# A change to a kernel

A Trainium2 kernel in Tile. Each change is traced through the code before it is run; then its result is given, and at the end why.

## The inputs

From the reference program:

~~~python
kernel_name = 'mk_conv_preact_d2_conv_nhwc128_61e03d'
~~~

The reference program's inputs, by name, type and shape:

~~~text
x: float32 [32, 56, 56, 128]
L0_conv_rpb_table: float32 [169, 4]
L0_conv_w_qkv: float32 [384, 128]
L0_conv_w_proj: float32 [128, 128]
L0_conv_b_proj: float32 [128]
L1_conv_w0: float32 [128, 128, 32]
L1_conv_w1: float32 [128, 128, 32]
L1_conv_W1: float32 [128, 512]
L1_conv_b1: float32 [512]
L1_conv_W2: float32 [512, 128]
L1_conv_b2: float32 [128]
~~~

## The kernel

This version passes the check below.

~~~python
from contextlib import ExitStack
import numpy as np
import concourse.bass as bass
import concourse.tile as tile
from concourse import mybir
from concourse._compat import with_exitstack
F32 = mybir.dt.float32
AF = mybir.ActivationFunctionType
ALU = mybir.AluOpType
AX = mybir.AxisListType
P = 128
S = 56
C = 128
WS = 7
SS = 3
NH = 4
HD = C // NH
WT = WS * WS
NWR = S // WS
RT = WS * S
NT = S * S
NM = 32
FF = 512
NF = FF // P
TC = 2 * S
NCH = NT // TC
NG = NT // (8 * S)
GT = 8 * S
NL = 4 * S
JP = 64
HB = 512
HALVES = (slice(0, P // 2), slice(P // 2, P))
LINE = (slice(0, S), slice(JP, JP + S))
SQRT_S = float(np.sqrt(float(S)))
QS = HD ** (-0.5)
FF_GROUPS = (HB, HB, HB, HB, HB, 320, 256)
FF_AT = (8, 9, 10, 12, 13, 14, 15)
KB = 32
CONV_BEGIN = NWR + 3
@with_exitstack
def swin_fourier_kernel(
    ctx: ExitStack,
    tc: tile.TileContext,
    x: bass.AP,
    rpb_rev: bass.AP,
    w_qkv_t: bass.AP,
    w_proj_t: bass.AP,
    b_proj: bass.AP,
    w0: bass.AP,
    w1: bass.AP,
    W1: bass.AP,
    b1: bass.AP,
    W2: bass.AP,
    b2: bass.AP,
    shift_mask: bass.AP,
    group_avg: bass.AP,
    dct: bass.AP,
    idct_w: bass.AP,
    idct_h: bass.AP,
    out: bass.AP,
):
    nc = tc.nc
    NB = x.shape[0]
    const = ctx.enter_context(tc.tile_pool(name="const", bufs=1))
    big = ctx.enter_context(tc.tile_pool(name="big", bufs=1))
    work = ctx.enter_context(tc.tile_pool(name="work", bufs=2))
    small = ctx.enter_context(tc.tile_pool(name="small", bufs=2))
    psum = ctx.enter_context(tc.tile_pool(name="psum", bufs=2, space=bass.MemoryType.PSUM))
    dram = ctx.enter_context(tc.tile_pool(name="dram", bufs=2, space=bass.MemoryType.DRAM))
    def bank(tag, bufs):
        return psum.tile([P, HB], F32, tag=tag, name=tag, bufs=bufs)
    def attn_bank():
        return bank("pa", 4)
    def conv_bank():
        return bank("pc", 4)
    def chunks_of(t, b, n0, n1):
        tok = t[b].rearrange("h w c -> (h w) c")
        wrap = (S - SS) // 2
        def rows(a, e, t0):
            part = tok[t0 : t0 + (e - a) * TC].rearrange("(n r p) c -> r p n c", r=2, p=S)
            for r, ps in enumerate(LINE):
                yield a, e, ps, part[r]
        if n0 < wrap:
            e = min(n1, wrap)
            yield from rows(n0, e, SS * S + n0 * TC)
        if n0 <= wrap < n1:
            yield wrap, wrap + 1, LINE[0], t[b, S - 1].unsqueeze(1)
            yield wrap, wrap + 1, LINE[1], t[b, 0].unsqueeze(1)
        if n1 > wrap + 1:
            a = max(n0, wrap + 1)
            yield from rows(a, n1, (2 * a + SS) % S * S)
    def halved(dst, lhsT, rhs, start=True, stop=True):
        for p in range(0, dst.shape[0], P // 2):
            ps = slice(p, min(p + P // 2, dst.shape[0]))
            nc.tensor.matmul(dst[ps], lhsT=lhsT[:, ps], rhs=rhs, start=start, stop=stop)
    def load_tokens(im, i):
        n0, n1 = WS * i // 2, WS * (i + 1) // 2
        t = xr_sb[i % 2]
        for a, e, p, src in chunks_of(x, im.b, n0, n1):
            nc.sync.dma_start(t[p, a - n0 : e - n0], src)
        im.xr[i] = t
    def add_bias(im, i):
        n = WS * (i + 1) // 2 - WS * i // 2
        piece = im.xr[i][:, :n]
        nc.gpsimd.tensor_tensor(
            piece, piece, bproj.unsqueeze(1).to_broadcast([P, n, C]), ALU.add
        )
    HW = S // 2
    y_of = [big.tile([P, NM * S + JP - S], F32, tag=f"y{k}", name=f"y{k}") for k in range(2)]
    def load_quarter(b, k, u):
        if b:
            t = work.tile([P, HW, KB], F32, tag="xin", name="xin", bufs=1)
        elif u:
            t = others[k]
        else:
            t = y_of[k][:, : S * KB].rearrange("p (w c) -> p w c", w=S)
            others.append(t[:, HW:])
            t = t[:, :HW]
        rows = slice(k * (S - KB), k * (S - KB) + KB)
        for cb in range(C // KB):
            cs = slice(cb * KB, (cb + 1) * KB)
            queue = nc.scalar if b == 0 and cb % 2 else nc.sync
            queue.dma_start(t[cs], x[b, rows, u * HW : (u + 1) * HW, cs])
        return t
    xins, others = {}, []
    for k in range(2):
        for u in range(2):
            xins[0, k, u] = load_quarter(0, k, u)
    x1 = big.tile([P, NCH, C], F32, tag="x1", name="x1")
    xr_sb = [big.tile([P, 4, C], F32, tag=f"xr{i}", name=f"xr{i}") for i in range(2)]
    oT_sb = [big.tile([P, 2 * RT + JP - S], F32, tag=f"oT{i}", name=f"oT{i}") for i in range(2)]
    for t in xr_sb:
        nc.gpsimd.memset(t, 0.0)
    for t in oT_sb:
        nc.gpsimd.memset(t[:, 2 * RT :], 0.0)
    for t in y_of:
        nc.gpsimd.memset(t[:, NM * S :], 0.0)
    valid = const.tile([P, 1], F32, tag="valid", name="valid")
    nc.gpsimd.memset(valid, 0.0)
    for ps in LINE:
        nc.gpsimd.memset(valid[ps], 1.0)
    FIRST = ("wqkv", "bproj")
    def const_load(shape, src, name):
        t = const.tile(shape, F32, tag=name, name=name)
        (nc.scalar if name in FIRST else nc.sync).dma_start(t, src)
        return t
    wqkv = const_load([P, 3 * C], w_qkv_t, "wqkv")
    wproj = const_load([P, C], w_proj_t, "wproj")
    bproj = const_load([P, C], b_proj.partition_broadcast(P), "bproj")
    rpb = work.tile([P, 4, C], F32, tag="zT", name="rpb").rearrange("p n c -> p (n c)")
    rpb = rpb[:, : NH * WT].rearrange("p (h y x) -> p h y x", h=NH, y=WS)
    nc.vector.memset(rpb, 0.0)
    span = 2 * WS - 1
    with nc.allow_non_contiguous_dma(reason="relative position bias, once"):
        cols = work.tile([P, 4, C], F32, tag="zT", name="rpb_cols").rearrange("p n c -> p (n c)")
        cols = cols[:WS, : NH * span * WS].rearrange("p (h y x) -> p h y x", h=NH, y=span)
        for ix in range(WS):
            src = bass.AP(
                rpb_rev.tensor, rpb_rev.offset + WS - 1 - ix, [[span, NH * span], [1, WS]]
            )
            nc.gpsimd.dma_start(
                cols[ix : ix + 1].rearrange("p h y x -> p (h y) x"), src.unsqueeze(0)
            )
        for iy in range(WS):
            nc.gpsimd.dma_start(
                rpb[iy * WS : (iy + 1) * WS], cols[:, :, WS - 1 - iy : span - iy]
            )
    nc.gpsimd.dma_start(rpb[JP : JP + WT], rpb[0:WT])
    mask_sb = work.tile([P, 4, C], F32, tag="res", name="mask").rearrange("p n c -> p (n c)")
    mask_sb = mask_sb[:, : 4 * WT].rearrange("p (r k j) -> p r k j", r=2, k=2)
    nc.vector.memset(mask_sb, 0.0)
    for hh in range(2):
        rows = slice(hh * JP, hh * JP + WT)
        for k, src in enumerate((shift_mask[:, 0, 0:WT], shift_mask[:, 2, JP : JP + WT])):
            nc.gpsimd.dma_start(mask_sb[rows, :, k], src.rearrange("r p j -> p r j"))
    NP = NWR // 2
    bm = const.tile([P, 2, 2, NP, 2, WT], F32, tag="bm", name="bm")
    nc.gpsimd.memset(bm, 0.0)
    rpb_f = rpb.rearrange("p (t u) y x -> p t u (y x)", u=2)
    def bias_and_mask(engine, r, t, half):
        rows = slice(half * JP, half * JP + WT)
        for k, p0, p1 in ((0, 0, NP - half), (1, NP - half, NP)):
            for p in range(p0, p1):
                engine.tensor_tensor(
                    bm[rows, r, t, p],
                    rpb_f[rows, t],
                    mask_sb[rows, r, k].unsqueeze(1).to_broadcast([WT, 2, WT]),
                    ALU.add,
                )
    with nc.allow_non_contiguous_dma(reason="constant, once"):
        every = group_avg.rearrange("p (g c) -> p g c", c=4)[:, :, 0]
        gavg = const_load([P, C // 4], every, "gavg")
    dct_w = const.tile([P, NM, 2], F32, tag="dct_w", name="dct_w")
    dct_h = const.tile([P, NM, 2], F32, tag="dct_h", name="dct_h")
    dct_k = dct.rearrange("p (k q) -> p k q", q=2)
    for ps in LINE:
        r = ps.start
        nc.sync.dma_start(dct_w[ps], dct_k[:S])
        nc.sync.dma_start(dct_h[r : r + S - SS], dct_k[SS:S])
        nc.sync.dma_start(dct_h[r + S - SS : r + S], dct_k[:SS])
    idctw = const.tile([P, 2 * S], F32, tag="idctw", name="idctw")
    idcth = const.tile([P, S, 2], F32, tag="idcth", name="idcth")
    def back_weights(li):
        if li == 0:
            nc.gpsimd.memset(idctw, 0.0)
            nc.gpsimd.memset(idcth, 0.0)
        with nc.allow_non_contiguous_dma(reason="constant, once"):
            for blk in range(4 * li, 4 * li + 4):
                ls = slice(blk * NM // 2, (blk + 1) * NM // 2)
                modes = slice(blk // 2 * NM + blk % 2, (blk // 2 + 1) * NM, 2)
                nc.sync.dma_start(idctw[ls], idct_w[modes, li * 2 * S : (li + 1) * 2 * S])
                src = idct_h.rearrange("p (h r) -> p h r", r=4)[modes, :, 2 * li : 2 * li + 2]
                nc.sync.dma_start(idcth[ls, : S - SS], src[:, SS:])
                nc.sync.dma_start(idcth[ls, S - SS :], src[:, :SS])
    w1sb = const.tile([P, NM, C], F32, tag="w1sb", name="w1sb")
    w0sb = const.tile([P, NM, C], F32, tag="w0sb", name="w0sb")
    def mix_weights(k):
        dst, src = ((w1sb, w1), (w0sb, w0))[k // 4]
        m = slice(k % 4 * NM // 4, (k % 4 + 1) * NM // 4)
        nc.scalar.dma_start(dst[:, m], src[:, m])
    wff1 = const.tile([P, FF], F32, tag="wff1", name="wff1")
    b1sb = const.tile([P, NF], F32, tag="b1sb", name="b1sb")
    wff2 = const.tile([P, NF, C], F32, tag="wff2", name="wff2")
    b2sb = const.tile([P, C], F32, tag="b2sb", name="b2sb")
    b2half = const.tile([P, JP], F32, tag="b2half", name="b2half")
    def ff_weights():
        nc.sync.dma_start(wff1, W1)
        nc.sync.dma_start(b1sb, b1.rearrange("(f p) -> p f", p=P))
        nc.sync.dma_start(wff2, W2.rearrange("(f p) o -> p f o", p=P))
        nc.sync.dma_start(b2sb, b2.partition_broadcast(P))
        for hs in HALVES:
            nc.sync.dma_start(b2half[hs], b2[hs].partition_broadcast(JP))
    mhalf = const.tile([P, 1], F32, tag="mhalf", name="mhalf")
    nc.gpsimd.memset(mhalf, -0.5)
    gmean = const.tile([P, JP], F32, tag="gmean", name="gmean")
    nc.gpsimd.memset(gmean, 0.0)
    for ps in LINE:
        nc.gpsimd.memset(gmean[ps], 1.0 / (4 * NT))
    k_sb = big.tile([P, 2, NWR, WT], F32, tag="k", name="k")
    heads = const.tile([P, 2], F32, tag="heads", name="heads")
    nc.vector.memset(heads, 0.0)
    for h in range(NH):
        nc.vector.memset(heads[h * HD : (h + 1) * HD, h % 2 : h % 2 + 1], 1.0)
    q_sb = big.tile([P, RT + JP - WT], F32, tag="q", name="q")
    nc.gpsimd.memset(q_sb, 0.0)
    v_sb = [big.tile([P, NP, C], F32, tag=f"v{i}", name=f"v{i}") for i in range(3)]
    a_sb = [big.tile([P, NH, NP, WT], F32, tag=f"a{i}", name=f"a{i}") for i in range(2)]
    def attn_buffer(r):
        return a_sb[r % 3 if r < CONV_BEGIN + 4 else r % 2]
    blocks = [
        big.tile([P, 2, NH * NP, KB], F32, tag=f"blocks{i}", name=f"blocks{i}") for i in range(2)
    ]
    for t in blocks:
        nc.gpsimd.memset(t, 0.0)
    class Image:
        pass
    def image_begin(b):
        im = Image()
        im.b = b
        im.half, im.xw, im.xr, im.eT = {}, {}, {}, {}
        return im
    ROWS = (KB, KB + SS)
    def turn_quarter(im, k, u):
        slot = WS * ROWS[k]
        if u == 0:
            im.half[k] = big.tile(
                [P, NWR * WS * ROWS[1] + JP - WT], F32, tag="xw", name="xw", bufs=3
            )
            nc.vector.memset(im.half[k][:, NWR * slot : NWR * slot + JP - WT], 0.0)
        slots = im.half[k][:, : NWR * slot].rearrange("p (j h s) -> p s j h", j=NWR, s=WS)
        slots = slots[:, :, :, :KB]
        xin = xins.pop((im.b, k, u)).rearrange("p (m s) c -> p s m c", s=WS)
        m0, m1 = u * NP, (u + 1) * NP
        nc.vector.transpose(slots[:, : WS - SS, m0:m1], xin[:, SS:])
        if u == 0:
            nc.vector.transpose(slots[:, WS - SS :, NWR - 1], xin[:, :SS, 0])
            nc.vector.transpose(slots[:, WS - SS :, : NP - 1], xin[:, :SS, 1:])
        else:
            nc.vector.transpose(slots[:, WS - SS :, m0 - 1 : m1 - 1], xin[:, :SS])
        im.first = (SS * WS, WS * WS)
        windows = im.half[k][:, : NWR * slot].rearrange("p (j t) -> p j t", j=NWR)
        for i in range(NP):
            t0 = im.first[k] + i * WT
            im.xw[NP * k + i] = windows[:, :, t0 : t0 + WT]
    def copy_wrap(im, copy):
        a, b = (
            t[:, : NWR * WS * n].rearrange("p (j h s) -> p j h s", j=NWR, s=WS)
            for t, n in zip((im.half[0], im.half[1]), ROWS)
        )
        copy(b[:, :, KB:], a[:, :, :SS])
    def row_stats(im, i):
        if i == 0:
            im.st = small.tile([P, NWR, 6], F32, tag="st0", name="st0", bufs=2)
        nc.vector.bn_stats(im.st[:, i], im.xw[i])
    stat = const.tile([P, C // 4], F32, tag="stat", name="stat")
    nc.vector.memset(stat, 0.0)
    def image_norm(im):
        GR = C // 16
        def average(out, src):
            sums = small.tile([P, GR], F32, tag="gsums", name="gsums", bufs=2)
            nc.vector.tensor_reduce(
                sums, src.rearrange("p (g c) -> p g c", c=4), axis=AX.X, op=ALU.add
            )
            nc.vector.tensor_scalar(
                out.rearrange("p (g c) -> p g c", c=4),
                sums.unsqueeze(2).to_broadcast([P, GR, 4]),
                0.25,
                None,
                ALU.mult,
            )
        nc.vector.bn_aggr(stat[:, 0:2], im.st)
        turned = small.tile([P, 32], F32, tag="turned", name="turned", bufs=2)
        nc.vector.transpose(turned, stat)
        mean = small.tile([P, 2, 32], F32, tag="gmeans", name="gmeans", bufs=1)
        average(mean[:, 0], turned)
        yield
        nc.vector.tensor_tensor(turned, turned, mean[:, 0], ALU.subtract)
        nc.vector.tensor_tensor(turned, turned, turned, ALU.mult)
        average(mean[:, 1], turned)
        back = small.tile([P, 2, 32], F32, tag="back", name="back", bufs=2)
        nc.vector.transpose(
            back.rearrange("p k c -> p (k c)"), mean.rearrange("p k c -> p (k c)")
        )
        gm = back[:, 0, 0:1]
        im.mean = small.tile([P, 1], F32, tag="mean0", name="mean0")
        nc.vector.tensor_scalar(im.mean, gm, -1.0, None, ALU.mult)
        ve = small.tile([P, 1], F32, tag="ve", name="ve")
        nc.vector.scalar_tensor_tensor(
            out=ve, in0=back[:, 0, 1:2], scalar=1e-5, in1=back[:, 1, 0:1], op0=ALU.add, op1=ALU.add
        )
        rstd = small.tile([P, 1], F32, tag="rstd0", name="rstd0")
        nc.gpsimd.tensor_tensor(rstd, ve, mhalf, ALU.pow)
        im.w = work.tile([P, 3 * C], F32, tag="wn", name="wn")
        im.bias = small.tile([P, 5], F32, tag="bqkv", name="bqkv")
        yield
        nb = small.tile([P, 1], F32, tag="nb0", name="nb0")
        nc.vector.scalar_tensor_tensor(
            out=nb, in0=gm, scalar=-1.0, in1=rstd, op0=ALU.mult, op1=ALU.mult
        )
        nc.scalar.mul(im.w, wqkv, rstd)
        yield
        pb = attn_bank()
        halved(pb[:, 0:1], wqkv[:, 2 * C :], nb)
        nc.vector.tensor_copy(im.bias[:, 2:3], pb[:, 0:1])
        yield
    def attn_qk(im, i):
        def product(part):
            p = attn_bank()
            w = im.w[:, part * C : (part + 1) * C]
            halved(p[:, :RT].rearrange("p (j t) -> p j t", t=WT), w, im.xw[i])
            if i == 0:
                halved(p[:, RT : RT + 1], w, im.mean)
            return p
        pq = product(0)
        if i == 0:
            nc.scalar.mul(im.bias[:, 0:1], pq[:, RT : RT + 1], QS)
        nc.scalar.activation(
            q_sb[:, :RT], pq[:, :RT], AF.Identity, bias=im.bias[:, 0:1], scale=QS
        )
        pk = product(1)
        if i == 0:
            for u in range(2):
                nc.scalar.mul(
                    im.bias[:, 3 + u : 4 + u], pk[:, RT : RT + 1], heads[:, u : u + 1]
                )
        for u in range(2):
            nc.scalar.activation(
                k_sb[:, u],
                pk[:, :RT].rearrange("p (w j) -> p w j", j=WT),
                AF.Identity,
                bias=im.bias[:, 3 + u : 4 + u],
                scale=heads[:, u : u + 1],
            )
    def attn_v(im, i, r):
        pv = attn_bank()
        for w in range(NWR):
            t0 = w * WS * ROWS[i // NP] + im.first[i // NP] + i % NP * WT
            nc.tensor.matmul(
                pv[HALVES[w % 2], w // 2 * C : (w // 2 + 1) * C],
                lhsT=im.half[i // NP][:, t0 : t0 + JP],
                rhs=im.w[:, 2 * C : 3 * C],
                start=True,
                stop=True,
            )
        nc.scalar.copy(v_sb[r % 3].rearrange("j p c -> j (p c)"), pv)
    def attn_scores(im, i, r):
        q, a = q_sb, attn_buffer(r)
        ps = [attn_bank(), attn_bank()]
        for pr in range(NP):
            for hp in range(2):
                cs = HALVES[hp]
                for e in range(2):
                    w = 2 * pr + e
                    nc.tensor.matmul(
                        ps[hp][HALVES[e], pr * 2 * WT : (pr + 1) * 2 * WT],
                        lhsT=q[cs, w * WT : w * WT + JP],
                        rhs=k_sb[cs, :, w],
                        start=True,
                        stop=True,
                    )
        for hp in range(2):
            nc.vector.tensor_tensor(
                a[:, 2 * hp : 2 * hp + 2, :, 0:WT].rearrange("p u w j -> p w u j"),
                ps[hp][:, :RT].rearrange("p (w u j) -> p w u j", u=2, j=WT),
                bm[:, i // (NWR - 1), hp],
                ALU.add,
            )
    def attn_max(r):
        a3 = attn_buffer(r).rearrange("p t w j -> p (t w) j")
        mx = small.tile([P, 2 * NWR], F32, tag="mx", name="mx")
        nc.vector.tensor_reduce(mx, a3, axis=AX.X, op=ALU.max)
        nc.gpsimd.tensor_tensor(
            a3, a3, mx.unsqueeze(2).to_broadcast([P, 2 * NWR, WT]), ALU.subtract
        )
    def attn_exp(r):
        a2 = attn_buffer(r).rearrange("p t w j -> p (t w j)")
        nc.scalar.activation(a2, a2, AF.Exp)
    def attn_recip(r):
        a3 = attn_buffer(r).rearrange("p t w j -> p (t w) j")
        sm = small.tile([P, 2 * NWR], F32, tag="sm", name="sm")
        nc.vector.tensor_reduce(sm, a3, axis=AX.X, op=ALU.add)
        rs = small.tile([P, 2 * NWR], F32, tag="rs", name="rs")
        nc.vector.reciprocal(rs, sm)
        return rs
    def attn_divide(r, rs):
        a3 = attn_buffer(r).rearrange("p t w j -> p (t w) j")
        dst = blocks[r % 2]
        lo, hi = (slice(0, KB), slice(KB, JP)), (slice(JP, JP + KB), slice(JP + KB, P))
        halves = [(slice(0, P), slice(0, P), k, k) for k in range(2)]
        for a, b in (lo, hi):
            halves += [(a, b, 1, 0), (b, a, 0, 1)]
        for to, src, k, kb in halves:
            n = (KB, WT - KB)[kb]
            nc.gpsimd.tensor_tensor(
                dst[to, k, :, :n],
                a3[src, :, kb * KB : kb * KB + n],
                rs[src].unsqueeze(2).to_broadcast([src.stop - src.start, 2 * NWR, n]),
                ALU.mult,
            )
    def attn_transpose(im, i, r):
        eT = work.tile([P, NH * NP, JP], F32, tag="eT", name="eT")
        nc.vector.transpose(eT.rearrange("p t (k j) -> p k t j", k=2), blocks[r % 2])
        im.eT[i] = eT
    def attn_values(im, i, r):
        v = v_sb[r % 3]
        po = [attn_bank(), attn_bank()][::-1]
        HALF = RT // 2
        po4 = [p[:, :HALF].rearrange("p (r n s) -> p n r s", r=WS, s=WS) for p in po]
        eT = im.eT.pop(i)
        for pr in range(NP):
            for h in range(NH):
                for u in range(2):
                    ks = slice(u * JP, u * JP + WT)
                    nc.tensor.matmul(
                        po4[u][h * HD : (h + 1) * HD, pr],
                        lhsT=v[ks, pr, h * HD : (h + 1) * HD],
                        rhs=eT[ks, h * NP + pr, :WT],
                        start=True,
                        stop=True,
                    )
        if i % 2 == 0:
            im.oT = oT_sb[i // 2 % 2]
        oT = im.oT
        oTr = oT[:, i % 2 * RT : (i % 2 + 1) * RT].rearrange("p (r x) -> p r x", x=S)
        for u in range(2):
            src = po[u][:, :HALF].rearrange("p (r f x) -> p r f x", r=WS, f=NP)
            n = NP - u
            dst = bass.AP(
                oTr.tensor,
                oTr[:, :, SS + u * WS :].offset,
                [oTr.ap[0], [S, WS], [2 * WS, n], [1, WS]],
            )
            parts = [(dst, src[:, :, :n])]
            if u:
                parts += [
                    (oTr[:, :, S - WS + SS :], src[:, :, n, : WS - SS]),
                    (oTr[:, :, 0:SS], src[:, :, n, WS - SS :]),
                ]
            for d, f in parts:
                if u:
                    nc.vector.tensor_scalar(d, f, im.bias[:, 2:3], None, ALU.add)
                else:
                    nc.scalar.activation(d, f, AF.Identity, bias=im.bias[:, 2:3])
    def attn_project(im, i):
        if i == 0:
            im.scr = dram.tile([S, S, C], F32, tag="scr", name="scr", bufs=2)
        oT = im.oT
        n0, n1 = WS * i // 2, WS * (i + 1) // 2
        base = i // 2 * WS
        pp = attn_bank()
        for n in range(n0, n1):
            for r, hs in enumerate(HALVES):
                t0 = (n - base) * TC + r * S
                nc.tensor.matmul(
                    pp[hs, (n - n0) * C : (n - n0 + 1) * C],
                    lhsT=oT[:, t0 : t0 + JP],
                    rhs=wproj,
                    start=True,
                    stop=True,
                )
        piece = x1[:, n0:n1]
        nc.vector.tensor_tensor(
            piece,
            pp[:, : (n1 - n0) * C].rearrange("p (n c) -> p n c", c=C),
            im.xr[i][:, : n1 - n0],
            ALU.add,
        )
        dst = im.scr[2 * n0 : 2 * n1].rearrange("(n r) w c -> r w n c", r=2)
        for r, ps in enumerate(LINE):
            nc.sync.dma_start(dst[r], piece[ps])
    def attn_sums(im, i):
        n0, n1 = WS * i // 2, WS * (i + 1) // 2
        piece = x1[:, n0:n1]
        if i == 0:
            im.part = small.tile([P, 4, 2, C // 4], F32, tag="part", name="part", bufs=1)
            im.tot = small.tile([P, 2, C // 4], F32, tag="tot", name="tot")
        nc.vector.tensor_reduce(
            im.part[:, i % 4, 0],
            piece.rearrange("p n (g c) -> p g n c", c=4),
            axis=AX.XY,
            op=ALU.add,
        )
    def attn_squares(im, i):
        n0, n1 = WS * i // 2, WS * (i + 1) // 2
        piece = x1[:, n0:n1]
        sq = im.xr.pop(i)[:, : n1 - n0]
        nc.scalar.activation(sq, piece, AF.Square, scale=valid)
        nc.vector.tensor_reduce(
            im.part[:, i % 4, 1],
            sq.rearrange("p n (g c) -> p g n c", c=4),
            axis=AX.XY,
            op=ALU.add,
        )
    def add_sums(im, i):
        if i:
            nc.gpsimd.tensor_tensor(
                im.tot, im.part[:, 0] if i == 1 else im.tot, im.part[:, i % 4], ALU.add
            )
    def fourier_stats(im):
        pg = attn_bank()
        for k, t in enumerate((im.tot, im.part[:, (NWR - 1) % 4])):
            t = t.rearrange("p k g -> p (k g)")
            for hs in HALVES:
                nc.tensor.matmul(
                    pg[hs, : C // 2], lhsT=gmean, rhs=t, start=(k == 0), stop=(k == 1)
                )
        own = small.tile([P, 2, C // 4], F32, tag="own", name="own", bufs=1)
        nc.vector.scalar_tensor_tensor(
            out=own,
            in0=pg[:, : C // 2].rearrange("p (k g) -> p k g", k=2),
            scalar=4.0,
            in1=gavg.unsqueeze(1).to_broadcast([P, 2, C // 4]),
            op0=ALU.mult,
            op1=ALU.mult,
        )
        ms = small.tile([P, 2], F32, tag="ms", name="ms")
        nc.vector.tensor_reduce(ms, own, axis=AX.X, op=ALU.add)
        yield
        nvar = small.tile([P, 1], F32, tag="nm2", name="nm2")
        nc.vector.scalar_tensor_tensor(
            out=nvar,
            in0=ms[:, 0:1],
            scalar=ms[:, 0:1],
            in1=ms[:, 1:2],
            op0=ALU.mult,
            op1=ALU.subtract,
        )
        ve = small.tile([P, 1], F32, tag="ve1", name="ve1")
        nc.gpsimd.tensor_scalar(ve, nvar, -1.0, 1e-5, ALU.mult, ALU.add)
        rstd = small.tile([P, 1], F32, tag="rstd1", name="rstd1")
        nc.gpsimd.tensor_tensor(rstd, ve, mhalf, ALU.pow)
        im.rstd = rstd
        yield
        shift = small.tile([P, 1], F32, tag="shift", name="shift")
        nc.vector.scalar_tensor_tensor(
            out=shift, in0=ms[:, 0:1], scalar=-SQRT_S, in1=rstd, op0=ALU.mult, op1=ALU.mult
        )
        im.shift = shift
        yield
    CH = 7
    def transform(im, width, h):
        if width:
            toks = [x1[:, 2 * CH * h : 2 * CH * (h + 1)]]
        else:
            toks = [im.cols.pop(2 * h + j) for j in range(2)]
        dct_sb = (dct_w if width else dct_h)[:, :, 0]
        py = [conv_bank(), conv_bank()]
        at = 0
        for tok in toks:
            n = tok.shape[1] * KB
            for g in range(C // KB):
                cs = slice(g * KB, (g + 1) * KB)
                for r, ps in enumerate(LINE):
                    nc.tensor.matmul(
                        py[r][cs, at : at + n],
                        lhsT=dct_sb[ps],
                        rhs=tok[ps, :, cs],
                        start=True,
                        stop=True,
                    )
            at += n
        im.py[width, h] = py
    def turn_modes(im, width, h):
        im.modes[width, h] = []
        for p in im.py.pop((width, h)):
            t = work.tile([P, 4, C], F32, tag="z", name="modes", bufs=4)
            t = t.rearrange("p k c -> p (k c)")[:, : 2 * CH * KB]
            nc.vector.transpose(t, p[:, : 2 * CH * KB])
            im.modes[width, h].append(t)
    def scale_modes(im, width, h, r):
        y = y_of[width][:, : NM * S].rearrange("p (k h n r) -> p h r n k", k=NM, h=2, r=2)[:, h]
        t = im.modes[width, h][r]
        nc.scalar.mul(y[:, r], t.rearrange("p (n k) -> p n k", k=NM), im.rstd)
    def shift_modes(im, width):
        y = y_of[width][:, :S]
        nc.scalar.activation(y, y, AF.Identity, bias=im.shift)
    def load_columns(im, g):
        t = work.tile([P, CH, C], F32, tag="htok", name="htok", bufs=2)
        src = im.scr.rearrange("h (n r) c -> r h n c", r=2)
        for r, ps in enumerate(LINE):
            nc.sync.dma_start(t[ps], src[r, :, CH * g : CH * (g + 1)])
        im.cols[g] = t
    def mix(im, width, g):
        wmix = w0sb if width else w1sb
        y = y_of[width]
        if g == 0:
            im.zscr[width] = dram.tile([S, 2, NM // 2, C], F32, tag="zscr", name="zscr", bufs=3)
        pz = conv_bank()
        for c in range(4):
            for u in range(2):
                k = 8 * g + 2 * c + u
                nc.tensor.matmul(
                    pz[u * JP : (u + 1) * JP, c * C : (c + 1) * C],
                    lhsT=y[:, k * S : k * S + JP],
                    rhs=wmix[:, k],
                    start=True,
                    stop=True,
                )
        z = work.tile([P, 4, C], F32, tag="z", name="z", bufs=4)
        nc.scalar.copy(z.rearrange("p k c -> p (k c)"), pz)
        for u in range(2):
            nc.sync.dma_start(
                im.zscr[width][:, u, 4 * g : 4 * g + 4], z[u * JP : u * JP + S]
            )
    LINES = [(l, min(16, S - l)) for l in range(0, S, 16)]
    def load_modes(im, width, g):
        l0, n = LINES[g]
        zT = work.tile([P, 4, C], F32, tag="zT", name="zT", bufs=2)
        nc.sync.dma_start(
            zT[:, : n // 4],
            im.zscr[width][l0 : l0 + n].rearrange("(m r) u k c -> (r u k) m c", r=4),
        )
        im.zT[width, g] = zT
    def modes_back(im, width, g):
        if not width and g == 0:
            im.xf = big.tile([P, S, S], F32, tag="xf", name="xf", bufs=2)
        zT = im.zT.pop((width, g))
        idct = idctw if width else idcth.rearrange("p h r -> p (h r)")
        l0, n = LINES[g]
        nch = n // 4
        px = [conv_bank(), conv_bank()]
        for c in range(nch):
            for li, ls in enumerate(HALVES):
                for hs in HALVES:
                    nc.tensor.matmul(
                        px[li][hs, c * 2 * S : (c + 1) * 2 * S],
                        lhsT=zT[ls, c, hs],
                        rhs=idct[ls, :],
                        start=True,
                        stop=True,
                    )
        im.px[width, g] = px
    def fetch_back(im, width, g):
        l0, n = LINES[g]
        nch = n // 4
        px = im.px.pop((width, g))
        for li in range(2):
            src = px[li][:, : nch * 2 * S]
            if width:
                dst = im.xf[:, l0 : l0 + n].rearrange("p (c l r) w -> p l c (r w)", l=2, r=2)
                nc.vector.tensor_tensor(
                    dst[:, li], src.rearrange("p (c m) -> p c m", c=nch), dst[:, li], ALU.add
                )
            else:
                dst = im.xf[:, :, l0 : l0 + n].rearrange("p h (c l r) -> p l c h r", l=2, r=2)
                nc.scalar.copy(dst[:, li], src.rearrange("p (c h r) -> p c h r", c=nch, r=2))
    def ff_in(im, g):
        t0, n = sum(FF_GROUPS[:g]), FF_GROUPS[g]
        k, last = n // P, n % P
        xff = im.xf.rearrange("p r w -> p (r w)")
        scr_tok = im.scr.rearrange("h w c -> (h w) c")
        res = work.tile([P, 4, C], F32, tag="res", name="res")
        nc.sync.dma_start(
            res[:, :k], scr_tok[t0 : t0 + k * P].rearrange("(n p) c -> p n c", p=P)
        )
        if last:
            for hs in HALVES:
                nc.sync.dma_start(res[hs, k, :JP], scr_tok[t0 + k * P : t0 + n, hs])
        im.res = res
        im.hid = []
        for f in range(NF):
            ph = conv_bank()
            halved(ph[:, :n], wff1[:, f * P : (f + 1) * P], xff[:, t0 : t0 + n])
            hf = work.tile([P, HB], F32, tag="hid", name="hid", bufs=NF)
            nc.scalar.activation(hf[:, :n], ph[:, :n], AF.Relu, bias=b1sb[:, f : f + 1])
            im.hid.append(hf)
    def ff_bias(im, g):
        k, last = FF_GROUPS[g] // P, FF_GROUPS[g] % P
        nc.gpsimd.tensor_tensor(
            im.res[:, :k],
            im.res[:, :k],
            b2sb.unsqueeze(1).to_broadcast([P, k, C]),
            ALU.add,
        )
        if last:
            part = im.res[:, k, :JP]
            nc.gpsimd.tensor_tensor(part, part, b2half, ALU.add)
    def ff_out(im, g):
        t0, n = sum(FF_GROUPS[:g]), FF_GROUPS[g]
        k, last = n // P, n % P
        res = im.res
        out_tok = out[im.b].rearrange("h w c -> (h w) c")
        pf = conv_bank()
        for c in range(k):
            for f in range(NF):
                halved(
                    pf[:, c * C : (c + 1) * C],
                    im.hid[f][:, c * P : (c + 1) * P],
                    wff2[:, f],
                    start=(f == 0),
                    stop=(f == NF - 1),
                )
        if last:
            for f in range(NF):
                for hs in HALVES:
                    nc.tensor.matmul(
                        pf[hs, k * C : k * C + JP],
                        lhsT=im.hid[f][:, k * P : k * P + JP],
                        rhs=wff2[:, f, hs],
                        start=(f == 0),
                        stop=(f == NF - 1),
                    )
        alone = im.b == NB - 1 and g == len(FF_GROUPS) - 1
        parts = [(c, c + 1) for c in range(k)] if alone else [(0, k)]
        for c0, c1 in parts:
            nc.vector.tensor_tensor(
                res[:, c0:c1],
                pf[:, c0 * C : c1 * C].rearrange("p (n c) -> p n c", c=C),
                res[:, c0:c1],
                ALU.add,
            )
        if last:
            part = res[:, k, :JP]
            nc.vector.tensor_tensor(part, pf[:, k * C : k * C + JP], part, ALU.add)
        c = 0
        while c < k:
            o = t0 + c * P + SS * S
            if o < NT < o + P:
                nc.sync.dma_start(out_tok[o:NT], res[: NT - o, c])
                nc.sync.dma_start(out_tok[: o + P - NT], res[NT - o :, c])
                c += 1
                continue
            e = c + 1
            while not alone and e < k and (o >= NT or o + (e + 1 - c) * P <= NT):
                e += 1
            o %= NT
            nc.sync.dma_start(
                out_tok[o : o + (e - c) * P].rearrange("(n p) c -> p n c", p=P), res[:, c:e]
            )
            c = e
        if last:
            o = (t0 + k * P + SS * S) % NT
            for hs in HALVES:
                nc.sync.dma_start(out_tok[o : o + JP, hs], res[hs, k, :JP])
    images = {}
    def row(r):
        return (images[r // NWR], r % NWR) if 0 <= r < NB * NWR else (None, 0)
    def fourier(cycle):
        b, c = divmod(cycle - CONV_BEGIN, NWR)
        return [(images[b - k], c + k * NWR) for k in (1, 0) if 0 <= b - k < NB]
    def back_groups(c):
        if c in (5, 6, 7, 8):
            return [(c >= 7, (c + 1) % 2 * 2 + j) for j in range(2)]
        return []
    def load_back(cycle):
        for im, c in fourier(cycle):
            for width, g in back_groups(c):
                load_modes(im, width, g)
    def start_stats(im):
        im.stats = fourier_stats(im)
        im.cols, im.zT, im.zscr = {}, {}, {}
        im.py, im.modes, im.px = {}, {}, {}
        next(im.stats)
    def load_first(cycle):
        for im, c in fourier(cycle):
            if c == 0:
                load_columns(im, 0)
                load_columns(im, 1)
    def divide(cycle):
        if row(cycle - 1)[0]:
            attn_divide(cycle - 1, attn_recip(cycle - 1))
    def turn(cycle):
        im, i = row(cycle - 2)
        if im:
            attn_transpose(im, i, cycle - 2)
    def next_tokens(cycle):
        im, i = row(cycle - 2)
        if im:
            load_tokens(im, i)
    def tokens_bias(cycle):
        im, i = row(cycle - 3)
        if im:
            add_bias(im, i)
    def halves_first(cycle):
        begins = [im for im, c in fourier(cycle) if c == 0]
        last, j = row(cycle - 4)
        if cycle % NWR == NWR - 1:
            norm_step(cycle)
        tokens_bias(cycle)
        if cycle == CONV_BEGIN or (cycle - 1) % NWR not in EARLY:
            divide(cycle)
        if last and cycle > CONV_BEGIN:
            attn_sums(last, j)
        next_quarter(cycle)
        im, i = row(cycle)
        if im:
            attn_qk(im, i)
            if i == NWR - 2:
                wrap_rows(cycle)
        if last and cycle > CONV_BEGIN:
            attn_squares(last, j)
        next_tokens(cycle)
        if cycle % NWR == 0:
            norm_step(cycle)
        for im, c in fourier(cycle):
            if c in FF_AT:
                ff_in(im, FF_AT.index(c))
        for im in begins:
            start_stats(im)
    def behind_max(cycle):
        if cycle % NWR == NWR - 1:
            norm_step(cycle)
        turn(cycle)
        for im, c in fourier(cycle):
            if c == 0:
                next(im.stats, None)
            if c in FF_AT:
                ff_bias(im, FF_AT.index(c))
        last, j = row(cycle - 4)
        if last and j < NWR - 1:
            add_sums(last, j)
        next_groups(cycle)
    def has_ff(cycle):
        return any(c in FF_AT for _, c in fourier(cycle))
    def half_columns(cycle, rest=False):
        for im, c in fourier(cycle):
            if rest and c != 3:
                continue
            if c == 3:
                for g in range(2):
                    mix(im, False, g + 2 * rest)
            elif c in (4, 5):
                for g in (2 * c - 8, 2 * c - 7):
                    mix(im, True, g)
    def quarters(cycle):
        def back():
            for im, c in fourier(cycle):
                for j, (width, g) in enumerate(back_groups(c)):
                    modes_back(im, width, g)
                    if not (c == 8 and j):
                        fetch_back(im, width, g)
        if not has_ff(cycle):
            back()
        im, i = row(cycle)
        if im:
            attn_scores(im, i, cycle)
        if has_ff(cycle):
            back()
    def eighths(cycle):
        im, i = row(cycle - 3)
        if im:
            attn_values(im, i, cycle - 3)
        for im, c in fourier(cycle):
            if c == 0:
                for h in range(2):
                    transform(im, True, h)
                    turn_modes(im, True, h)
                next(im.stats)
            if c == 1:
                for r in range(2):
                    scale_modes(im, True, 1, r)
                shift_modes(im, True)
            if c in (1, 2):
                transform(im, False, c - 1)
                if c == 1:
                    for g in range(2):
                        load_columns(im, g + 2)
    def last_fetch(cycle):
        for im, c in fourier(cycle):
            if c == 8:
                fetch_back(im, *back_groups(c)[1])
    def columns_turn(cycle):
        for im, c in fourier(cycle):
            if c in (1, 2):
                turn_modes(im, False, c - 1)
    def scale_first(cycle, r):
        for im, c in fourier(cycle):
            if c == 0 and r == 0:
                for k in range(2):
                    scale_modes(im, True, 0, k)
            elif c in (1, 2):
                scale_modes(im, False, c - 1, r)
                if (c, r) == (2, 1):
                    shift_modes(im, False)
    def norm_step(cycle):
        b = (cycle + 1) // NWR
        if b < NB:
            im = images[b]
            if not hasattr(im, "norm"):
                im.norm = image_norm(im)
            next(im.norm)
    def next_steps(cycle):
        b, i = divmod(cycle, NWR)
        steps = {
            0: ((0, 0), (0, 1), ()),
            1: (None, None, (0, 1, 2, 3)),
            4: ((1, 0), None, ()),
            5: ((1, 1), None, (4, 5)),
            6: (None, None, (6, 7)),
        }
        if b == 0:
            steps[0] = (None, None, ())
            steps[1] = ((0, 0), None, ())
            steps[2] = ((0, 1), None, ())
            steps[3] = (None, None, (0, 1, 2, 3))
        none = (None, None, ())
        return (b + 1, *(steps.get(i, none) if b + 1 < NB else none))
    def next_quarter(cycle):
        b, quarter, late, _ = next_steps(cycle)
        if quarter:
            turn_quarter(images[b], *quarter)
        if late:
            xins[(b, *late)] = load_quarter(b, *late)
    def wrap_rows(cycle):
        b = next_steps(cycle)[0]
        if b < NB:
            copy_wrap(images[b], nc.scalar.copy)
    def next_groups(cycle):
        b, _, late, rows = next_steps(cycle)
        if late:
            turn_quarter(images[b], *late)
        for j in rows:
            row_stats(images[b], j)
    def last_out(cycle):
        for im, c in fourier(cycle):
            if c in FF_AT:
                ff_out(im, FF_AT.index(c))
    EARLY = (0, 3, 4, 5, 7)
    def halves_last(cycle):
        im, i = row(cycle)
        if im:
            attn_v(im, i, cycle)
        scale_first(cycle, 0)
        if has_ff(cycle):
            half_columns(cycle)
        half_columns(cycle, True)
        load_back(cycle + 1)
        next_begin(cycle)
        if cycle % NWR == NWR - 1:
            norm_step(cycle)
        if row(cycle)[0]:
            attn_exp(cycle)
        scale_first(cycle, 1)
        if row(cycle)[0] and cycle % NWR in EARLY:
            divide(cycle + 1)
        im, j = row(cycle - 3)
        if im:
            last_out(cycle)
            attn_project(im, j)
    def next_begin(cycle):
        b, quarter, _, _ = next_steps(cycle + 1)
        if quarter:
            if quarter == (0, 0):
                images[b] = image_begin(b)
            xins[(b, *quarter)] = load_quarter(b, *quarter)
    def first_rows(cycle):
        im, i = row(cycle)
        im3, i3 = row(cycle - 3)
        if im:
            attn_qk(im, i)
        if cycle == NWR:
            norm_step(cycle)
        last, j = row(cycle - 4)
        if last:
            attn_sums(last, j)
        if cycle >= NWR:
            next_quarter(cycle)
        if cycle:
            attn_exp(cycle - 1)
        if im3:
            attn_values(im3, i3, cycle - 3)
        tokens_bias(cycle)
        if im:
            attn_scores(im, i, cycle)
            attn_max(cycle)
        if last:
            attn_squares(last, j)
            add_sums(last, j)
        divide(cycle)
        turn(cycle)
        if im3:
            attn_project(im3, i3)
        if cycle in (0, NWR - 1):
            norm_step(cycle)
        next_tokens(cycle)
        if im:
            attn_v(im, i, cycle)
        if cycle == 0:
            for half in range(2):
                bias_and_mask(nc.vector, 1, 1, half)
        next_begin(cycle)
        if cycle < NWR:
            next_quarter(cycle)
        if cycle == NWR - 2:
            wrap_rows(cycle)
        next_groups(cycle)
        if cycle == NWR - 2:
            for _ in range(2):
                norm_step(NWR - 1)
        if 1 < cycle < 10:
            mix_weights(cycle - 2)
        if cycle in (6, 7):
            back_weights(cycle - 6)
        if cycle == 8:
            ff_weights()
        if cycle == CONV_BEGIN - 1:
            attn_sums(im3, i3)
            attn_squares(im3, i3)
            attn_exp(cycle)
    ET = mybir.EngineType
    with tc.manual_schedule(engines={ET.PE, ET.Activation, ET.DVE, ET.Pool}):
        images[0] = image_begin(0)
        for k in range(2):
            for u in range(2):
                turn_quarter(images[0], k, u)
            if k:
                copy_wrap(images[0], nc.vector.tensor_copy)
            for i in range(NP * k, NP * k + NP):
                row_stats(images[0], i)
        for _ in range(3):
            norm_step(-1)
        for r, t in ((0, 0), (0, 1), (1, 0)):
            for half in range(2):
                bias_and_mask(nc.vector, r, t, half)
        extra = big.tile([P, S, S], F32, tag="xf", name="a_extra", bufs=2)
        extra = extra.rearrange("p r w -> p (r w)")[:, : NH * NP * WT]
        extra = extra.rearrange("p (t w j) -> p t w j", t=NH, w=NP)
        a_sb.append(extra)
        for cycle in range(NB * NWR + CONV_BEGIN + FF_AT[-1] - NWR + 1):
            if cycle < CONV_BEGIN:
                first_rows(cycle)
                continue
            halves_first(cycle)
            if not row(cycle - 3)[0]:
                eighths(cycle)
                columns_turn(cycle)
                behind_max(cycle)
                half_columns(cycle)
                half_columns(cycle, True)
                scale_first(cycle, 0)
                scale_first(cycle, 1)
                load_first(cycle)
                last_out(cycle)
                quarters(cycle)
                last_fetch(cycle)
                load_back(cycle + 1)
                continue
            if not has_ff(cycle):
                half_columns(cycle)
            eighths(cycle)
            quarters(cycle)
            if row(cycle)[0]:
                attn_max(cycle)
            last_fetch(cycle)
            columns_turn(cycle)
            behind_max(cycle)
            load_first(cycle)
            halves_last(cycle)
def _constants():
    inner, edge = np.zeros(WS, np.int64), (np.arange(WS) >= WS - SS).astype(np.int64)
    mask = np.zeros((2, 3, P, WT), np.float32)
    for r, rows in enumerate((inner, edge)):
        for s in range(3):
            for half in range(2):
                cols = edge if (s == 2 and half == 1) else inner
                region = (2 * rows[:, None] + cols[None, :]).reshape(-1)
                m = np.where(region[:, None] != region[None, :], -100.0, 0.0)
                mask[r, s, half * JP : half * JP + WT] = m
    gavg = np.kron(np.eye(C // 4), np.full((4, 4), 0.25)).astype(np.float32)
    n = np.arange(S)
    d = np.cos(np.pi * (n[None, :] + 0.5) * np.arange(NM)[:, None] / S) * np.sqrt(2.0 / S)
    d[0] = np.sqrt(1.0 / S)
    two, four = np.eye(2), np.eye(4)
    dct = np.einsum("rq,kw->rwkq", two, d).reshape(TC, 2 * NM)
    idct_w = np.einsum("rq,kw->rkqw", four, d).reshape(4 * NM, NL)
    idct_h = np.einsum("rq,kh->rkhq", four, d).reshape(4 * NM, NL)
    out = {"shift_mask": mask, "group_avg": gavg, "dct": dct}
    out |= {"idct_w": idct_w, "idct_h": idct_h}
    return {k: np.ascontiguousarray(v, dtype=np.float32) for k, v in out.items()}
def kernel(**inputs):
    import concourse.bacc as _bacc
    from concourse.bass_utils import run_bass_kernel_spmd as _run
    x = np.asarray(inputs["x"])
    given = {
        "x": x,
        "rpb_rev": np.asarray(inputs["L0_conv_rpb_table"])[::-1].T,
        "w_qkv_t": np.asarray(inputs["L0_conv_w_qkv"]).T,
        "w_proj_t": np.asarray(inputs["L0_conv_w_proj"]).T,
        "b_proj": inputs["L0_conv_b_proj"],
        "w0": np.asarray(inputs["L1_conv_w0"]).transpose(0, 2, 1),
        "w1": np.asarray(inputs["L1_conv_w1"]).transpose(0, 2, 1),
        "W1": inputs["L1_conv_W1"],
        "b1": inputs["L1_conv_b1"],
        "W2": inputs["L1_conv_W2"],
        "b2": inputs["L1_conv_b2"],
    }
    given |= _constants()
    nc = _bacc.Bacc("TRN2", target_bir_lowering=False, num_devices=1)
    arrays, args = {}, []
    for name, a in given.items():
        a = np.ascontiguousarray(a)
        arrays[f"in_{name}_dram"] = a
        args.append(
            nc.dram_tensor(
                f"in_{name}_dram", a.shape, mybir.dt.from_np(a.dtype), kind="ExternalInput"
            ).ap()
        )
    args.append(nc.dram_tensor("out_0_dram", x.shape, F32, kind="ExternalOutput").ap())
    with tile.TileContext(nc) as tc:
        swin_fourier_kernel(tc, *args)
    r = _run(nc, [arrays], core_ids=[0])
    return r.results[0]["out_0_dram"]
~~~

## The check

Each version is built for the chip and then run in the instruction-level simulator with its race detector on. The run must end, and the outputs must be finite and agree with the reference within bounds. A version can fail by a data race, a semaphore race, a deadlock, NaN or inf, wrong values, a read of memory that it has not written, or a refusal by the build. The simulator fills memory that was never written with NaN and refuses most reads of bytes that still belong to an earlier tile. Tile gives a tile its slot at its first write; tiles of one tag take their slots in the order in which the code first writes them, while other ready work may be reordered; a deadlock over slots is found when the kernel is built. The race detector takes semaphore waits and drains, with what follows from them, as order. Queue order serves between TensorE's matmuls and transposes, except in the row-tile case below; on another engine it does not order a compute instruction's write after an earlier compute instruction's read, whatever the distance. It also counts as data races, when nothing orders them, two engines on one PSUM bank and 32-partition quadrant, reads included; two matmuls from different row tiles of one tiling mode into one bank and quadrant; and two Pool instructions in which different Q7 cores both read or both write the same 16 partitions, the cores being counted from each operand's start partition. A wait on an engine's compute instruction covers its earlier compute instructions. Most reads of SBUF or PSUM bytes last written under another tensor's name are refused, padding included.

## Change 1, to the kernel above

~~~diff
--- before.py
+++ after.py
@@ -4,6 +4,7 @@
 import concourse.tile as tile
 from concourse import mybir
 from concourse._compat import with_exitstack
+from concourse.masks import make_identity
 F32 = mybir.dt.float32
 AF = mybir.ActivationFunctionType
 ALU = mybir.AluOpType
@@ -37,6 +38,7 @@
 FF_AT = (8, 9, 10, 12, 13, 14, 15)
 KB = 32
 CONV_BEGIN = NWR + 3
+TURNED_BY_PE = 2 * NWR
 @with_exitstack
 def swin_fourier_kernel(
     ctx: ExitStack,
@@ -236,6 +238,8 @@
     nc.gpsimd.memset(gmean, 0.0)
     for ps in LINE:
         nc.gpsimd.memset(gmean[ps], 1.0 / (4 * NT))
+    ident = work.tile([P, HB], F32, tag="hid", name="ident", bufs=NF)[:, :P]
+    make_identity(nc, ident)
     k_sb = big.tile([P, 2, NWR, WT], F32, tag="k", name="k")
     heads = const.tile([P, 2], F32, tag="heads", name="heads")
     nc.vector.memset(heads, 0.0)
@@ -244,9 +248,13 @@
     q_sb = big.tile([P, RT + JP - WT], F32, tag="q", name="q")
     nc.gpsimd.memset(q_sb, 0.0)
     v_sb = [big.tile([P, NP, C], F32, tag=f"v{i}", name=f"v{i}") for i in range(3)]
-    a_sb = [big.tile([P, NH, NP, WT], F32, tag=f"a{i}", name=f"a{i}") for i in range(2)]
+    AT = NH * NP * WT
+    a_ends = [big.tile([P, AT + JP - WT], F32, tag=f"a{i}", name=f"a{i}") for i in range(2)]
+    a_sb = [t[:, :AT].rearrange("p (t w j) -> p t w j", t=NH, w=NP) for t in a_ends]
+    for t in a_ends:
+        nc.gpsimd.memset(t[:, AT:], 0.0)
     def attn_buffer(r):
-        return a_sb[r % 3 if r < CONV_BEGIN + 4 else r % 2]
+        return a_sb[r % 3 if r < TURNED_BY_PE + 2 else r % 2]
     blocks = [
         big.tile([P, 2, NH * NP, KB], F32, tag=f"blocks{i}", name=f"blocks{i}") for i in range(2)
     ]
@@ -309,7 +317,7 @@
                 ALU.mult,
             )
         nc.vector.bn_aggr(stat[:, 0:2], im.st)
-        turned = small.tile([P, 32], F32, tag="turned", name="turned", bufs=2)
+        turned = small.tile([P, 32], F32, tag="turned", name="turned", bufs=1)
         nc.vector.transpose(turned, stat)
         mean = small.tile([P, 2, 32], F32, tag="gmeans", name="gmeans", bufs=1)
         average(mean[:, 0], turned)
@@ -424,6 +432,11 @@
         return rs
     def attn_divide(r, rs):
         a3 = attn_buffer(r).rearrange("p t w j -> p (t w) j")
+        if r < TURNED_BY_PE:
+            nc.gpsimd.tensor_tensor(
+                a3, a3, rs.unsqueeze(2).to_broadcast([P, 2 * NWR, WT]), ALU.mult
+            )
+            return
         dst = blocks[r % 2]
         lo, hi = (slice(0, KB), slice(KB, JP)), (slice(JP, JP + KB), slice(JP + KB, P))
         halves = [(slice(0, P), slice(0, P), k, k) for k in range(2)]
@@ -439,6 +452,24 @@
             )
     def attn_transpose(im, i, r):
         eT = work.tile([P, NH * NP, JP], F32, tag="eT", name="eT")
+        if r < TURNED_BY_PE:
+            a2 = a_ends[r % 3]
+            for g in range(0, NH * NP, NWR):
+                pt = conv_bank()
+                for k in range(NWR):
+                    for u, hs in enumerate(HALVES):
+                        nc.tensor.matmul(
+                            pt[u * JP : (u + 1) * JP, k * WT : (k + 1) * WT],
+                            lhsT=a2[:, (g + k) * WT : (g + k) * WT + JP],
+                            rhs=ident[:, u * JP : u * JP + WT],
+                            start=True,
+                            stop=True,
+                        )
+                nc.scalar.copy(
+                    eT[:, g : g + NWR, :WT], pt[:, :RT].rearrange("p (k j) -> p k j", j=WT)
+                )
+            im.eT[i] = eT
+            return
         nc.vector.transpose(eT.rearrange("p t (k j) -> p k t j", k=2), blocks[r % 2])
         im.eT[i] = eT
     def attn_values(im, i, r):
@@ -1053,9 +1084,10 @@
             for half in range(2):
                 bias_and_mask(nc.vector, r, t, half)
         extra = big.tile([P, S, S], F32, tag="xf", name="a_extra", bufs=2)
-        extra = extra.rearrange("p r w -> p (r w)")[:, : NH * NP * WT]
-        extra = extra.rearrange("p (t w j) -> p t w j", t=NH, w=NP)
-        a_sb.append(extra)
+        extra = extra.rearrange("p r w -> p (r w)")[:, : AT + JP - WT]
+        nc.gpsimd.memset(extra[:, AT:], 0.0)
+        a_ends.append(extra)
+        a_sb.append(extra[:, :AT].rearrange("p (t w j) -> p t w j", t=NH, w=NP))
         for cycle in range(NB * NWR + CONV_BEGIN + FF_AT[-1] - NWR + 1):
             if cycle < CONV_BEGIN:
                 first_rows(cycle)
~~~

### Trace

1. Hunks in order.
 - Import of `make_identity`; constant `TURNED_BY_PE = 2 * NWR` = 16.
 - `ident`: a tile of pool `work`, tag `hid` (4 slots of 2048 B), first 128 columns, filled by `make_identity`.
 - `a_ends`: tags `a0`, `a1`, now [128, 799] (AT = 4·4·49 = 784, plus 15). `a_sb` becomes views of columns 0:784. Pool memsets columns 784:799.
 - `attn_buffer`: three-way rotation for r < 18 (it was r < 15), two-way after.
 - `turned`: 1 slot instead of 2.
 - `attn_divide`: for r < 16, one Pool multiply in place instead of writes to `blocks`.
 - `attn_transpose`: for r < 16, 32 matmuls into two `pc` banks, with two ScalarE copies to `eT`.
 - `extra` (tag `xf`): 799 columns, pad memset, appended to both lists.

2. Space. An `a` tile goes from 3136 B to 3196 B, padded to 3200 B: 2·64 = +128 B per partition. `turned` gives up one slot of 32·4 = 128 B. `ident` uses the existing `hid` slots and `extra` the existing `xf` slot. Net growth is 0 B. PSUM tags are unchanged: 4 `pa` + 4 `pc` = 8 banks.

3. Does the matmul give the transpose that `attn_values` expects? Output row j, column i is the sum over p of `a2[p, (g+k)*49 + j] * ident[p, u*64 + i]`, that is a2[u·64+i, (g+k)·49+j]. It lands in `pt[u*64 + j, k*49 + i]`, so eT[u·64+j, t, i] = a[u·64+i, t, j] with t = g+k. `attn_values` takes `rhs=eT[ks, h * NP + pr, :WT]` with keys j on partitions u·64..u·64+48, for t = h·4+pr. The `a` layout is [t = head][w = pair], so t indexes agree. First trip: g=0, k=0, columns 0:64. Middle: g=8, k=0, columns 392:456. Last: g=8, k=7, 735:799, exactly the tile's end. Values agree.

4. Does the K = 128 contraction meet NaN, which times 0 would be NaN? Partitions 49..63 and 113..127 of `a` are written: each scores matmul has 64 lhsT columns, `q[cs, w * WT : w * WT + JP]`; for w = 7 that reaches 343+64 = 407, where `q_sb` has 392+15 = 407 columns, zeroed by memset. `bm` is memset to 0 on those rows. The DVE add writes `a[:, 2*hp:2*hp+2, :, 0:WT]` on all partitions for both hp, so all 784 columns are written. After max subtraction the exponents are at most 1 and each row sum is positive. Columns 784:799 are zero through `memset(t[:, AT:], 0.0)`, under the same tile name. For `extra` the slice is cut to 799 first and its pad memset is in the cycle-independent prologue. No unwritten operand remains.

5. `ident`: `make_identity` receives a [128, 128] fp32 view; its body is not printed. Its columns 0:49 and 64:113 are what the matmuls read. The other 384 columns of that tile are never read. Legal operands: fp32 SBUF lhsT and rhs, fp32 PSUM output.

6. Can `ident` block the `hid` tag? It takes the first of four slots. `ff_in` first runs at c = 8 for image 0: `divmod(cycle - 11, 8)` gives (1, 0) at cycle 19, k = 1, c = 8. Three hid tiles take free slots and the fourth waits for `ident`. Its last read is `turn` for r = 15, at cycle 17. PE has issued it two cycles before, so no cycle of waits.

7. PSUM output. Per bank, u = 0 writes partitions 0..63, u = 1 writes 64..127; k gives columns k·49, up to 392 = RT. All have K = 128, so no different row tiles meet. `start=True` clears written-bits over the bank and the quadrants written, but the Trainium skill's PSUM page says data stay; nothing accumulates here, so earlier columns survive. ScalarE reads `pt[:, :RT]`, all written, after PE's completion through a Tile wait; that engine may read PSUM and write SBUF. The bank's next user waits for that copy.

8. Do `pc` slots deadlock? Where is a bank held when `turn` asks for two? In cycles 12 and 13 `transform(im, False, ...)` holds two from `eighths` until `columns_turn`, and `columns_turn(cycle)` precedes `behind_max(cycle)`, which calls `turn`. In cycle 11 each transform is followed by `turn_modes`. In cycles 16, 17 (c = 5, 6) each `modes_back` is followed by `fetch_back`, as `not (c == 8 and j)` holds. Cycle 19 (c = 8) lies after the last PE turn. Every release is earlier in program order, so a slot can always be met.

9. Buffer rotation. In cycle c, scores write buffer c%3, the divide touches (c-1)%3, or c%3 after the scores where `EARLY` puts it at the end of the cycle, and `turn` reads (c-2)%3, distinct from both. Scores for r+3 come one cycle after the turn of r. Edge: r = 15 → 0 (turned at cycle 17), 16 → 1, 17 → 2, 18 → 0 (scores at cycle 18), 19 → 1. r = 16 is divided at the end of cycle 16, since 0 is in `EARLY`, before buffer 1 is rewritten at 19. `a_ends[r % 3]` for r < 16 names the same buffer as `attn_buffer`. Closed.

10. Longer life of `extra`: its last user is r = 17, divided by cycle 18. Image 0's `xf` is first written at cycle 16 (c = 5), in the second `xf` slot. Image 1's comes at cycle 24, after that release. With a shorter batch there are only fewer users. No wait is circular.

11. Divide branches. For r < 16, Pool multiplies `a3` in place, starting at partition 0 for all operands, so each core keeps its own 16 partitions. For r ≥ 16 the block form starts; `blocks` still hold the memset zeros in unwritten places. Could that memset race with the shifted block writes by other cores? Divide 16 waits on the DVE reciprocal, fed by ScalarE's exp, which waited on Pool's later subtract; a wait on an engine's compute instruction covers its earlier compute instructions, so the memset is ordered.

12. `eT`: the PE path leaves columns 49:64 unwritten, yet the read is `:WT` only. With two slots, the turn in cycle c writes the slot read by `attn_values` in cycle c-1. Engine cycle check: PE waits Pool's divide from cycle c-1 or c-2, ScalarE waits PE; all point backwards. Closed.

13. `turned` with one slot: its accessors are DVE operations in the first two steps of `image_norm`, and the next image's norm begins after those. `gmeans` holds one slot on the same pattern and Tile inserts the waits. Closed.

14. Weighing: no fault found. The riskiest new access is `lhsT=a2[:, (g + k) * WT : (g + k) * WT + JP]` at its last trip, reaching column 799 on all partitions; `nc.gpsimd.memset(t[:, AT:], 0.0)` and its counterpart for `extra` close it. The remainder is the unprinted body of `make_identity`. The forecast is a pass.

Verdict before the run: it passes the check (chance of passing: 88 in 100).

### Result

The version passed the check.

## Why change 1 passed

A near version read memory that it had not written, or went out of bounds:

~~~text
RuntimeError: Attempt to read data for psum tensor pc_426 (id: 16) accessed memory that's partially uninitialized
~~~

From that version to this one:

~~~diff
--- before.py
+++ after.py
@@ -249,5 +249,9 @@
     nc.gpsimd.memset(q_sb, 0.0)
     v_sb = [big.tile([P, NP, C], F32, tag=f"v{i}", name=f"v{i}") for i in range(3)]
-    a_sb = [big.tile([P, NH, NP, WT], F32, tag=f"a{i}", name=f"a{i}") for i in range(2)]
+    AT = NH * NP * WT
+    a_ends = [big.tile([P, AT + JP - WT], F32, tag=f"a{i}", name=f"a{i}") for i in range(2)]
+    a_sb = [t[:, :AT].rearrange("p (t w j) -> p t w j", t=NH, w=NP) for t in a_ends]
+    for t in a_ends:
+        nc.gpsimd.memset(t[:, AT:], 0.0)
     def attn_buffer(r):
         return a_sb[r % 3 if r < TURNED_BY_PE + 2 else r % 2]
@@ -314,5 +318,5 @@
             )
         nc.vector.bn_aggr(stat[:, 0:2], im.st)
-        turned = small.tile([P, 32], F32, tag="turned", name="turned", bufs=2)
+        turned = small.tile([P, 32], F32, tag="turned", name="turned", bufs=1)
         nc.vector.transpose(turned, stat)
         mean = small.tile([P, 2, 32], F32, tag="gmeans", name="gmeans", bufs=1)
@@ -450,5 +454,5 @@
         eT = work.tile([P, NH * NP, JP], F32, tag="eT", name="eT")
         if r < TURNED_BY_PE:
-            a3 = attn_buffer(r).rearrange("p t w j -> p (t w) j")
+            a2 = a_ends[r % 3]
             for g in range(0, NH * NP, NWR):
                 pt = conv_bank()
@@ -456,6 +460,6 @@
                     for u, hs in enumerate(HALVES):
                         nc.tensor.matmul(
-                            pt[u * JP : u * JP + WT, k * WT : (k + 1) * WT],
-                            lhsT=a3[:, g + k],
+                            pt[u * JP : (u + 1) * JP, k * WT : (k + 1) * WT],
+                            lhsT=a2[:, (g + k) * WT : (g + k) * WT + JP],
                             rhs=ident[:, u * JP : u * JP + WT],
                             start=True,
@@ -1081,7 +1085,8 @@
                 bias_and_mask(nc.vector, r, t, half)
         extra = big.tile([P, S, S], F32, tag="xf", name="a_extra", bufs=2)
-        extra = extra.rearrange("p r w -> p (r w)")[:, : NH * NP * WT]
-        extra = extra.rearrange("p (t w j) -> p t w j", t=NH, w=NP)
-        a_sb.append(extra)
+        extra = extra.rearrange("p r w -> p (r w)")[:, : AT + JP - WT]
+        nc.gpsimd.memset(extra[:, AT:], 0.0)
+        a_ends.append(extra)
+        a_sb.append(extra[:, :AT].rearrange("p (t w j) -> p t w j", t=NH, w=NP))
         for cycle in range(NB * NWR + CONV_BEGIN + FF_AT[-1] - NWR + 1):
             if cycle < CONV_BEGIN:
~~~

The easiest place to break is the PSUM read after the PE transpose. `nc.scalar.copy(eT[:, g : g + NWR, :WT], pt[:, :RT]...)` reads all 128 partitions, while each half of the transpose has only 49 useful rows.

The near version wrote `pt[u * JP : u * JP + WT, ...]` from `lhsT=a3[:, g + k]`, so partitions 49..63 and 113..127 of the bank were never written. Its message names a `pc` tensor read as "partially uninitialized". It does not name the reader, but the ScalarE copy is the likely one.

The passing version takes 64 columns, `(g + k) * WT : (g + k) * WT + JP`, and writes `pt[u * JP : (u + 1) * JP, ...]`. All 128 rows are therefore written in every column up to 392.

The wider operand ends at 735 + 64 = 799 on the last trip. That is why `a0`, `a1` and `extra` have AT + JP - WT = 799 columns, and why the memsets on `AT:` supply the last 15. The extra rows hold values of the next (head, pair) block, or zeros on the last trip, and `attn_values` reads only partitions `u * JP` to `u * JP + WT`.

The deciding rule, that most reads of unwritten bytes are refused, this PSUM read among them, comes from the check and the message.

On a chip. No chip run of this version is shown, and a pass in the simulator leaves that open.

The trace in hindsight. The forecast was right. Step 7 decided it ("ScalarE reads `pt[:, :RT]`, all written"), supported by steps 3 and 4 on the 799-column reach and the zeroed pad. Step 5 rested on the unprinted body of `make_identity`; the pass settles that for the simulator. The slot orders argued in steps 6, 8 and 10 for `hid`, `pc` and `xf` built without a deadlock, and the one-slot `turned` of step 13 passed too.

To carry over. When a matmul transpose replaces another path, compare the partitions its outputs write with those its PSUM evacuation reads. If lhsT is widened to fill them, check the last slice against the tile's end and find who writes the pad.
